# A change to a kernel

A Trainium2 kernel in Tile for eight cores. Each change is traced through the code before it is run; then its result is given, and at the end why.

## The inputs

From the reference program:

~~~python
kernel_name = 'mk_seq_preln_d1_jaxref_r8_ee266e'
~~~

The reference program's inputs, by name, type and shape, before any split over the cores:

~~~text
L0_attn_x: bfloat16 [16, 256, 256]
L0_attn_w_q_down: bfloat16 [192, 256]
L0_attn_q_norm_w: bfloat16 [192]
L0_attn_w_q_nope: bfloat16 [2048, 192]
L0_attn_w_q_rope: bfloat16 [1024, 192]
L0_attn_w_kv_down: bfloat16 [64, 256]
L0_attn_kv_norm_w: bfloat16 [64]
L0_attn_w_k_nope: bfloat16 [2048, 64]
L0_attn_w_v_up: bfloat16 [2048, 64]
L0_attn_w_k_rope: bfloat16 [64, 256]
L0_attn_w_o: bfloat16 [256, 2048]
L0_ffn_up_kernel: bfloat16 [256, 1024]
L0_ffn_up_bias: bfloat16 [1024]
L0_ffn_down_kernel: bfloat16 [1024, 256]
L0_ffn_down_bias: bfloat16 [256]
~~~

## The kernel

This version passes the check below.

~~~python
from contextlib import ExitStack
import numpy as np
import ml_dtypes
import concourse.bass as bass
import concourse.tile as tile
from concourse import mybir
from concourse.kernels.custom_comms.mesh import tile_mesh_allgather_device
from concourse.libnrt import PhysicalAddress, get_dma_mask_from_physical, logical_to_physical_core_id
ALL = ("core_a", "core_b", "hbm")
GROUPS = [list(range(8))]
F32 = mybir.dt.float32
BF = mybir.dt.bfloat16
I32 = mybir.dt.int32
U16 = mybir.dt.uint16
AF = mybir.ActivationFunctionType
OP = mybir.AluOpType
AX = mybir.AxisListType
SHIFT = 55.0
SCALE = 192.0 ** -0.5
def input_shard_spec():
    return {
        "L0_attn_x": (ALL, None, None),
        "L0_attn_w_v_up": (ALL, None),
        "L0_attn_w_o": (None, ALL),
        "L0_ffn_up_kernel": (None, ALL),
        "L0_ffn_down_kernel": (ALL, None),
    }
def _tables():
    inv = 1.0 / 10000.0 ** (np.arange(0, 64, 2, dtype=np.float32) / 64.0)
    fr = np.arange(256, dtype=np.float32)[:, None] * inv[None, :]
    cos, sin = np.cos(fr), np.sin(fr)
    q = np.stack([np.tile(cos.T, (4, 1)), np.tile(sin.T, (4, 1))], axis=1)
    k = np.stack([cos.reshape(2, 128, 32), sin.reshape(2, 128, 32)], axis=0)
    k = k.transpose(2, 1, 0, 3)
    k = np.ascontiguousarray(k).astype(np.float32).reshape(128, 128)
    first = np.concatenate([np.eye(128).astype(ml_dtypes.bfloat16).view(np.float32), k], axis=1)
    return np.ascontiguousarray(first), q.astype(ml_dtypes.bfloat16)
def kernel(tc, ins, outs):
    nc = tc.nc
    out = outs[0]
    x = ins["L0_attn_x"]
    cst_np, qtab_np = _tables()
    cst_d = nc.inline_tensor(cst_np, name="cst")
    qtab_d = nc.inline_tensor(qtab_np, name="qtab")
    with (
        tc.sbuf_pool(name="const", bufs=1) as cp,
        tc.sbuf_pool(name="work", bufs=2) as wk,
        ExitStack() as stack,
    ):
        early = ExitStack()
        banks = {}
        for name in ("o", "m0", "m1"):
            banks[name] = stack.enter_context(tc.psum_pool(name=f"ps_{name}", bufs=1))
        for name in ("s0", "s1", "s2", "s3"):
            banks[name] = early.enter_context(tc.psum_pool(name=f"ps_{name}", bufs=1))
        def C(shape, dt, name):
            return cp.tile(shape, dt, name=name)
        def bank(i, shape, dt, name):
            return banks[i].tile(shape, dt, name=name, tag="p")
        turn = [0]
        held = [None]
        def psm(shape, dt, name):
            turn[0] ^= 1
            return bank(held[0] or ("m1", "m0")[turn[0]], shape, dt, name)
        def pso(shape, dt, name):
            return bank("o", shape, dt, name)
        cst = C([128, 192], F32, "cst")
        ident = cst[:, 0:64].bitcast(BF)
        ktab = cst[:, 64:192].rearrange("p (t c d) -> p t c d", t=2, c=2)
        x_sb = C([128, 4, 256], BF, "x_sb")
        natq = C([96, 2, 256], BF, "natq")
        natk = C([128, 256], BF, "natk")
        wqp = C([128, 3104], BF, "wq")
        wq = wqp[:, 0:3072].rearrange("p (h e q) -> p h e q", h=8, e=2)
        wk_ = C([128, 8, 2, 64], BF, "wk_")
        wr = C([128, 8, 192], BF, "wr")
        qtab = C([128, 2, 256], BF, "qtab_sb")
        nw = C([128, 256], BF, "nw")
        upb = C([8, 128], BF, "upb")
        upw = C([128, 2, 128], BF, "upw")
        dnw = C([128, 256], BF, "dnw")
        wv = C([128, 2, 64], BF, "wv")
        wo = C([128, 2, 256], BF, "wo")
        dbias = C([128, 256], BF, "dbias")
        def row(name, n):
            return ins[name][:].rearrange("(a b) -> a b", a=1).broadcast_to([128, n])
        xr = x[:, :, :].rearrange("b (s p) h -> p (b s) h", p=128)
        nc.sync.dma_start(out=x_sb[:, 0:2, :], in_=xr[:, 0:2, :])
        nc.scalar.dma_start(out=cst[:], in_=cst_d[:, :])
        nc.sync.dma_start(out=natq[:], in_=ins["L0_attn_w_q_down"][:, :].rearrange("(a p) h -> p a h", p=96))
        nc.sync.dma_start(out=natk[0:64, :], in_=ins["L0_attn_w_kv_down"][:, :])
        nc.sync.dma_start(out=natk[64:128, :], in_=ins["L0_attn_w_k_rope"][:, :])
        nc.sync.dma_start(out=wr[:], in_=ins["L0_attn_w_q_rope"][:, :].rearrange("(r j) q -> r j q", j=8))
        nc.sync.dma_start(out=x_sb[:, 2:4, :], in_=xr[:, 2:4, :])
        nc.sync.dma_start(out=wq, in_=ins["L0_attn_w_q_nope"][:, :].rearrange("(h p e) q -> p h e q", p=128, e=2))
        nc.sync.dma_start(out=wk_[:], in_=ins["L0_attn_w_k_nope"][:, :].rearrange("(h p e) q -> p h e q", p=128, e=2))
        nc.gpsimd.dma_start(out=nw[:, 0:192], in_=row("L0_attn_q_norm_w", 192))
        nc.gpsimd.dma_start(out=nw[:, 192:256], in_=row("L0_attn_kv_norm_w", 64))
        nc.gpsimd.dma_start(out=dnw[:], in_=ins["L0_ffn_down_kernel"][:, :])
        nc.gpsimd.dma_start(out=upw[:], in_=ins["L0_ffn_up_kernel"][:, :].rearrange("(k p) f -> p k f", p=128))
        nc.sync.dma_start(out=qtab[:], in_=qtab_d[:, :, :])
        nc.sync.dma_start(out=wo[:], in_=ins["L0_attn_w_o"][:, :].rearrange("(k p) v -> p k v", p=128))
        nc.sync.dma_start(out=wv[:], in_=ins["L0_attn_w_v_up"][:, :].rearrange("(h v) l -> v h l", v=128))
        nc.sync.dma_start(out=upb[:], in_=ins["L0_ffn_up_bias"][:].rearrange("(a b) -> a b", a=8))
        nc.sync.dma_start(out=dbias[:], in_=row("L0_ffn_down_bias", 256))
        nshift = C([128, 1], F32, "nshift")
        eps5 = C([128, 1], F32, "eps5")
        eps6 = C([128, 1], F32, "eps6")
        nhalf = C([128, 4], F32, "nhalf")
        ones = C([128, 1], BF, "ones")
        kt_tok = C([128, 4, 129], BF, "kt_tok")
        st = C([128, 4, 6], F32, "st")
        mv = C([128, 4, 2], F32, "mv")
        rs1 = C([128, 4], F32, "rs1")
        xn = C([128, 4, 256], BF, "xn")
        xnT = C([128, 2, 512], BF, "xnT")
        cqT = C([96, 2, 512], BF, "cqT")
        Kp = C([128, 512], BF, "Kp")
        ss = C([128, 4, 2], F32, "ss")
        rr = C([128, 4, 2], F32, "rr")
        wT = C([128, 2, 320], BF, "wT")
        junk = C([128, 256], BF, "junk")
        R = C([96, 2, 2, 16, 4, 8], BF, "R")
        M = C([96, 2, 1024], BF, "M")
        vcol = C([128, 8], F32, "vcol")
        pack = C([128, 768], BF, "pack")
        pall = C([128, 8, 768], BF, "pall")
        heads, Qps, abs_, t1s, t3s = [], [], [], [], []
        for b in range(2):
            heads.append(C([128, 16, 256], BF, f"Qp{b}"))
            Qps.append(heads[b][:].rearrange("p (g h) q -> p h g q", h=4))
            abs_.append(C([128, 2, 4, 256], BF, f"ab{b}"))
            t1s.append(C([128, 4, 256], BF, f"t1{b}"))
            t3s.append(C([128, 4, 256], BF, f"t3{b}"))
        def rsqrt_cols(dst, src, n, eps):
            nc.vector.tensor_scalar(dst, src, eps, None, op0=OP.add)
            nc.gpsimd.tensor_tensor(dst, dst, nhalf[:, 0:n], op=OP.pow)
        def rsqrt_act(dst, src, n, eps):
            lt = wk.tile([128, n], F32, name="lt")
            nc.scalar.activation(lt[:], src, AF.Ln, bias=(eps5 if eps == 1e-5 else eps6)[:], scale=1.0)
            nc.scalar.activation(dst, lt[:], AF.Exp, scale=-0.5)
        def ln1_stats(b, parts=(0, 1)):
            for i in parts:
                t = 2 * b + i
                nc.vector.bn_stats(st[:, t, :], x_sb[:, t, :])
                nc.vector.bn_aggr(mv[:, t, :], st[:, t, :])
        def ln1_rsqrt(b):
            rsqrt_act(rs1[:, 2 * b:2 * b + 2], mv[:, 2 * b:2 * b + 2, 1], 2, 1e-5)
        def ln1_apply(b):
            for t in (2 * b, 2 * b + 1):
                nc.vector.tensor_scalar(xn[:, t, :], x_sb[:, t, :], mv[:, t, 0:1], rs1[:, t:t + 1], op0=OP.subtract, op1=OP.mult)
        def down_weights():
            for kk in range(2):
                p = bank(("s0", "s1")[kk], [128, 320], BF, "wTp")
                cs = slice(kk * 128, kk * 128 + 128)
                for a in range(2):
                    nc.tensor.transpose(p[:, a * 96:a * 96 + 96], natq[:, a, cs], ident[0:96, 0:96])
                nc.tensor.transpose(p[:, 192:320], natk[:, cs], ident)
                nc.scalar.copy(wT[:, kk, :], p[:])
        def x_transposed(b):
            p = bank("m0", [128, 2, 256], BF, "xnTp")
            for i in range(2):
                for kk in range(2):
                    nc.tensor.transpose(p[:, kk, i * 128:i * 128 + 128], xn[:, 2 * b + i, kk * 128:kk * 128 + 128], ident)
            nc.vector.tensor_copy(xnT[:, :, b * 256:b * 256 + 256], p[:])
        def proj_mm(b, bk):
            pr = pso([128, 2, 512], F32, "pr")
            prs = [pr[:, i, 0:256] for i in range(2)]
            pk = bank(bk, [128, 2, 64], F32, "prk")
            for i in range(2):
                t = 2 * b + i
                for kk in range(2):
                    nc.tensor.matmul(prs[i], lhsT=xnT[:, kk, t * 128:t * 128 + 128], rhs=wT[:, kk, 0:256], start=(kk == 0), stop=(kk == 1))
            for i in range(2):
                t = 2 * b + i
                for kk in range(2):
                    nc.tensor.matmul(pk[:, i, :], lhsT=xnT[:, kk, t * 128:t * 128 + 128], rhs=wT[:, kk, 256:320], start=(kk == 0), stop=(kk == 1))
            return prs, pk
        def proj_norm(b, prs):
            for i in range(2):
                t = 2 * b + i
                nc.scalar.activation(junk[:, 0:192], prs[i][:, 0:192], AF.Square, scale=192.0 ** -0.5, accum_out=ss[:, t, 0:1])
                nc.scalar.activation(junk[:, 192:256], prs[i][:, 192:256], AF.Square, scale=0.125, accum_out=ss[:, t, 1:2])
            s2 = ss[:, 2 * b:2 * b + 2, :].rearrange("p t c -> p (t c)")
            r2 = rr[:, 2 * b:2 * b + 2, :].rearrange("p t c -> p (t c)")
            rsqrt_act(r2, s2, 4, 1e-6)
        def rope_k(b, pk):
            m1 = wk.tile([128, 2, 2, 32], F32, name="m1")
            m2 = wk.tile([128, 2, 2, 32], F32, name="m2")
            for i in range(2):
                prk = pk[:, i, :].rearrange("p (a d) -> p a d", a=2)
                cosb = ktab[:, i, 0:1, :].broadcast_to([128, 2, 32])
                sinb = ktab[:, i, 1:2, :].broadcast_to([128, 2, 32])
                nc.vector.tensor_tensor(m1[:, i], prk, cosb, op=OP.mult)
                nc.vector.tensor_tensor(m2[:, i], prk, sinb, op=OP.mult)
            kk_ = kt_tok[:, 2 * b:2 * b + 2, :]
            nc.gpsimd.tensor_tensor(kk_[:, :, 0:32], m1[:, :, 0, :], m2[:, :, 1, :], op=OP.subtract)
            nc.gpsimd.tensor_tensor(kk_[:, :, 32:64], m1[:, :, 1, :], m2[:, :, 0, :], op=OP.add)
        cqs = [C([128, 192], BF, f"cq{t}") for t in range(4)]
        def latents_q(b, prs):
            for i in range(2):
                nc.vector.scalar_tensor_tensor(cqs[2 * b + i][:], prs[i][:, 0:192], rr[:, 2 * b + i, 0:1], nw[:, 0:192], op0=OP.mult, op1=OP.mult)
        def latents_qT(b, p2):
            for i in range(2):
                for c in range(2):
                    nc.tensor.transpose(p2[:, c, i * 128:i * 128 + 128], cqs[2 * b + i][:, c * 96:c * 96 + 96], ident)
            nc.vector.tensor_copy(cqT[:, :, b * 256:b * 256 + 256], p2[:])
        def latents_kv(b, prs):
            for i in range(2):
                t = 2 * b + i
                nc.vector.scalar_tensor_tensor(kt_tok[:, t, 64:128], prs[i][:, 192:256], rr[:, t, 1:2], nw[:, 192:256], op0=OP.mult, op1=OP.mult)
        def keys(b, p3):
            for i in range(2):
                nc.tensor.transpose(p3[:, i * 128:i * 128 + 128], kt_tok[:, 2 * b + i, 0:128], ident)
            nc.scalar.copy(Kp[:, b * 256:b * 256 + 256], p3[:])
        def rope_weights_mm(c, bk):
            pb = bank(bk, [96, 8, 128], BF, "pb")
            for j in range(8):
                nc.tensor.transpose(pb[:, j, :], wr[:, j, c * 96:c * 96 + 96], ident)
            return pb
        def rope_weights_out(c, a, pb, copy):
            sv = pb[:].rearrange("p j (h a d) -> p a h d j", h=16, a=2)
            copy(R[:, c, a], sv[:, a])
        def absorbed_weights(c, bk):
            pa = bk()
            for J in range(8):
                for e in range(2):
                    for h2 in range(2):
                        ps = slice(64 * h2, 64 * h2 + 64)
                        o = J * 384 + e * 192 + c * 96
                        nc.tensor.matmul(pa[h2][:, J * 64:J * 64 + 64], lhsT=wqp[ps, o:o + 128], rhs=wk_[ps, J, e, :], start=(e == 0), stop=(e == 1))
            Mv = M[:, c, :].rearrange("p (j h l) -> p j h l", j=8, h=2)
            for h2 in range(2):
                nc.scalar.copy(Mv[:, :, h2, :], pa[h2][0:96, :].rearrange("p (j l) -> p j l", j=8))
        def rope_mm(b, g, dst):
            bs = slice(b * 256, b * 256 + 256)
            for a in range(2):
                for c in range(2):
                    l = R[:, c, a, 4 * g:4 * g + 4].rearrange("p h d j -> p (h d j)")
                    nc.tensor.matmul(dst[:, a, :], lhsT=l, rhs=cqT[:, c, bs], start=(c == 0), stop=(c == 1))
            return dst
        def rope_out(b, g, dst):
            nc.scalar.copy(abs_[b][:, :, g, :], dst)
        def rope_rot(b, g2, eng=None, fast=False):
            gs = slice(2 * g2, 2 * g2 + 2)
            A, B = abs_[b][:, 0, gs, :], abs_[b][:, 1, gs, :]
            t1, t3 = t1s[b], t3s[b]
            cosb = qtab[:, 0:1, :].broadcast_to([128, 2, 256])
            sinb = qtab[:, 1:2, :].broadcast_to([128, 2, 256])
            t2 = wk.tile([128, 2, 256], BF, name="t2")
            t4 = wk.tile([128, 2, 256], BF, name="t4")
            Q = Qps[b]
            eng = eng or nc.vector
            def place(a, e, ta, tb, op):
                for h4 in range(4):
                    ps = slice(32 * h4, 32 * h4 + 32)
                    dst = Q[32 * a:32 * a + 32, h4, gs, :]
                    if h4 == 0:
                        e.tensor_tensor(ta[:, gs], ta[:, gs], tb[:], op=op)
                    (nc.gpsimd if fast and h4 % 2 else nc.sync).dma_start(out=dst, in_=ta[ps, gs])
            nc.vector.tensor_tensor(t1[:, gs], A, cosb, op=OP.mult)
            nc.vector.tensor_tensor(t2[:], B, sinb, op=OP.mult)
            place(0, nc.vector, t1, t2, OP.subtract)
            eng.tensor_tensor(t3[:, gs], B, cosb, op=OP.mult)
            eng.tensor_tensor(t4[:], A, sinb, op=OP.mult)
            place(1, eng, t3, t4, OP.add)
        def latent_mm(b, jj, dst):
            bs = slice(b * 256, b * 256 + 256)
            for j in range(2):
                J = jj * 2 + j
                for c in range(2):
                    nc.tensor.matmul(dst[:, j, :], lhsT=M[:, c, J * 128:J * 128 + 128], rhs=cqT[:, c, bs], start=(c == 0), stop=(c == 1))
            return dst
        def latent_out(b, jj, dst, copy):
            Q2 = Qps[b][:, :, jj, :].rearrange("p (j e) q -> p e j q", e=2)
            for e in range(2):
                copy(Q2[64:128, e], dst[64 * e:64 * e + 64])
        def latent_pair_out(b, p, dst, copy):
            Q2 = Qps[b][:, :, 2 * p:2 * p + 2, :].rearrange("p (j e) g q -> p e g j q", e=2)
            for e in range(2):
                copy(Q2[64:128, e], dst[64 * e:64 * e + 64])
        wt_ = C([128, 16, 32], BF, "wt_")
        wa = C([128, 16, 32], BF, "wa")
        qa = C([128, 16, 32], BF, "qa")
        hi = C([128, 512], BF, "hi")
        lo = C([128, 512], BF, "lo")
        lo2 = C([128, 512], BF, "lo2")
        g4 = C([128, 16, 32], BF, "g4")
        g5 = C([128, 4, 128], BF, "g5")
        sclb = C([128, 16], BF, "sclb")
        iscb = C([128, 16], BF, "iscb")
        g5f = g5[:].rearrange("p a b -> p (a b)").bitcast(U16)
        wtf = wt_[:].rearrange("p a b -> p (a b)").bitcast(U16)
        def quant_a():
            pq = bank("s0", [128, 4, 128], BF, "pq")
            for kk in range(2):
                nc.tensor.transpose(pq[:, 2 + kk, :], dnw[:, kk * 128:kk * 128 + 128], ident)
            for kk in range(2):
                nc.tensor.transpose(pq[:, kk, :], upw[:, kk, :], ident)
            nc.vector.tensor_copy(wt_[:].rearrange("p a b -> p (a b)"), pq[:].rearrange("p a b -> p (a b)"))
        amax = C([128, 16], F32, "amax")
        isc = C([128, 16], F32, "isc")
        p2e = C([128, 16], F32, "p2e")
        def quant_b():
            nc.vector.tensor_scalar(wa[:].rearrange("p a b -> p (a b)").bitcast(U16), wtf, 0x7FFF, None, op0=OP.bitwise_and)
            nc.vector.tensor_reduce(amax[:], wa[:], axis=AX.X, op=OP.max)
        def quant_b2():
            nc.vector.tensor_scalar(amax[:], amax[:], 1e-30, None, op0=OP.max)
            nc.vector.tensor_scalar(p2e[:].bitcast(I32), amax[:].bitcast(I32), 0x7F800000, None, op0=OP.bitwise_and)
            nc.vector.tensor_scalar(sclb[:], p2e[:], 0.25, None, op0=OP.mult)
            nc.vector.reciprocal(isc[:], sclb[:])
            nc.vector.tensor_copy(iscb[:], isc[:])
            nc.gpsimd.tensor_tensor(qa[:], wa[:], iscb[:].unsqueeze(2).broadcast_to([128, 16, 32]), op=OP.mult)
        def quant_c():
            qf = qa[:].rearrange("p a b -> p (a b)")
            nc.vector.tensor_scalar(lo[:], qf, 0.25, 0.5, op0=OP.is_ge, op1=OP.mult)
            nc.vector.tensor_scalar(lo2[:], qf, 0.75, 0.5, op0=OP.is_ge, op1=OP.mult)
            nc.vector.tensor_scalar(hi[:], qf, 1.0, None, op0=OP.max)
            nc.vector.tensor_scalar(hi[:].bitcast(U16), hi[:].bitcast(U16), 0x20, None, op0=OP.add)
            nc.vector.tensor_scalar(hi[:].bitcast(U16), hi[:].bitcast(U16), 0xFFC0, None, op0=OP.bitwise_and)
            nc.vector.tensor_scalar(hi[:], hi[:], 6.0, -1.0, op0=OP.min, op1=OP.add)
            nc.vector.tensor_scalar(g5f, wtf, 0x8000, None, op0=OP.bitwise_and)
            nc.gpsimd.tensor_tensor(lo[:], lo[:], lo2[:], op=OP.add)
            nc.gpsimd.tensor_tensor(hi[:], hi[:], lo[:], op=OP.add)
            nc.gpsimd.tensor_tensor(g4[:], hi[:].rearrange("p (a b) -> p a b", a=16), sclb[:].unsqueeze(2).broadcast_to([128, 16, 32]), op=OP.mult)
        def quant_sign():
            nc.vector.tensor_tensor(g5f, g5f, g4[:].rearrange("p a b -> p (a b)").bitcast(U16), op=OP.bitwise_or)
        def quant_d(pz):
            for kk in range(4):
                nc.tensor.transpose(pz[:, kk, :], g5[:, kk, :], ident)
            nc.vector.tensor_copy(pack[:, 0:512], pz[:].rearrange("p a b -> p (a b)"))
        woT = C([128, 2, 256], BF, "woT")
        def value_weights_a(pw):
            for h in range(2):
                for kk in range(2):
                    nc.tensor.transpose(pw[:, h, kk * 128:kk * 128 + 128], wo[:, kk, h * 128:h * 128 + 128], ident)
            nc.vector.tensor_copy(woT[:], pw[:])
        def value_weights_b(pn):
            nc.tensor.matmul(pn[0:64, :], lhsT=wv[:, 0, :], rhs=woT[:, 0, :], start=True, stop=True)
            nc.tensor.matmul(pn[64:128, :], lhsT=wv[:, 1, :], rhs=woT[:, 1, :], start=True, stop=True)
            nc.vector.tensor_copy(pack[:, 512:768], pn[:])
        def up_bias(vps):
            nc.tensor.transpose(vps[:], upb[:], ident[0:8, 0:8])
            nc.vector.tensor_copy(vcol[:], vps[:])
        warm = C([128, 512], BF, "warm")
        def keep_warm(n, bk="m1"):
            pwm = bank(bk, [128, 512], F32, "pwm")
            for _ in range(n):
                nc.tensor.matmul(pwm[:], lhsT=warm[:, 0:128], rhs=warm[:], start=True, stop=True)
        ET = mybir.EngineType
        stack.enter_context(tc.manual_schedule(engines={ET.PE, ET.Activation, ET.DVE, ET.Pool}))
        nc.scalar.preload_act_table_set("natural_log_exp_and_others")
        nc.vector.memset(warm[:], 0.0)
        nc.gpsimd.memset(ones[:], 1.0)
        nc.vector.memset(eps5[:], 1e-5)
        nc.vector.memset(eps6[:], 1e-6)
        nc.vector.memset(nshift[:], -SHIFT)
        nc.vector.memset(wqp[:, 3072:3104], 0.0)
        nc.gpsimd.memset(kt_tok[:, :, 128:129], 1.0)
        nc.gpsimd.memset(nhalf[:], -0.5)
        V = nc.vector.tensor_copy
        A = nc.scalar.copy
        HB = [128, 2, 256]
        keep_warm(5)
        ln1_stats(0)
        ln1_rsqrt(0)
        ln1_apply(0)
        down_weights()
        keep_warm(1)
        x_transposed(0)
        ln1_stats(1, (0,))
        pb0 = rope_weights_mm(0, "s2")
        prs0, pk0 = proj_mm(0, "s3")
        for a in range(2):
            rope_weights_out(0, a, pb0, V)
        ln1_stats(1, (1,))
        quant_a()
        pb1 = rope_weights_mm(1, "s1")
        proj_norm(0, prs0)
        for a in range(2):
            rope_weights_out(1, a, pb1, A)
        keep_warm(2)
        latents_q(0, prs0)
        latents_qT(0, bank("m0", [96, 2, 256], BF, "p2"))
        latents_kv(0, prs0)
        rope_k(0, pk0)
        ln1_rsqrt(1)
        r0 = rope_mm(0, 0, bank("s2", HB, F32, "pr2")[:])
        r1 = rope_mm(0, 1, bank("m1", HB, F32, "pr2")[:])
        rope_out(0, 0, r0)
        rope_out(0, 1, r1)
        def m_pair():
            t = pso([128, 2, 512], F32, "pa")
            return [t[:, 0], t[:, 1]]
        absorbed_weights(0, m_pair)
        quant_b()
        rope_rot(0, 0, fast=True)
        absorbed_weights(1, lambda: [bank(n, [128, 512], F32, "pa")[:] for n in ("s0", "s3")])
        keys(0, bank("s1", [128, 256], BF, "p3"))
        ln1_apply(1)
        value_weights_a(bank("m0", [128, 2, 256], BF, "pw"))
        r2 = rope_mm(0, 2, bank("s2", HB, F32, "pr2")[:])
        r3 = rope_mm(0, 3, bank("m1", HB, F32, "pr2")[:])
        l0 = latent_mm(0, 0, bank("s0", HB, F32, "pl")[:])
        l1 = latent_mm(0, 1, bank("s3", HB, F32, "pl")[:])
        latent_out(0, 0, l0, A)
        latent_out(0, 1, l1, A)
        rope_out(0, 2, r2)
        rope_out(0, 3, r3)
        x_transposed(1)
        quant_b2()
        prs1, pk1 = proj_mm(1, "m0")
        rope_k(1, pk1)
        rope_rot(0, 1, fast=True)
        early.close()
        ps_s_stack = ExitStack()
        ps_s = ps_s_stack.enter_context(tc.psum_pool(name="ps_s", bufs=2, reuse_waits="tile"))
        rl = C([128, 2, 4, 2, 4], F32, "rl")
        x2 = C([128, 4, 256], F32, "x2")
        xn2 = C([128, 4, 256], BF, "xn2")
        xn2T = C([128, 2, 512], BF, "xn2T")
        y = C([128, 4, 256], BF, "y")
        OT0 = C([128, 8, 256], BF, "OT0")
        OT1 = C([128, 8, 256], BF, "OT1")
        OTs = (OT0, OT1)
        Ps = {}
        Ons = {}
        def S(k, kt):
            b, g2, hp = k // 4, k % 4 // 2, k % 2
            if kt == 0:
                Ps[k] = wk.tile([128, 2, 2, 2, 256], BF, name="P", bufs=4)
            sc = ps_s.tile([128, 2, 512], F32, name="sc", tag="s")
            for i in range(2):
                nc.tensor.matmul(
                    sc[:, i, :].rearrange("p (g q) -> p g q", g=2), lhsT=Kp[:, b * 256 + kt * 128:b * 256 + kt * 128 + 128],
                    rhs=Qps[b][:, 2 * hp + i, 2 * g2:2 * g2 + 2, :],
                    start=True, stop=True,
                )
            nc.scalar.activation(Ps[k][:, kt].rearrange("p h g q -> p (h g q)"), sc[:].rearrange("p h q -> p (h q)"), AF.Exp, bias=nshift[:], scale=SCALE)
        def AV(k, alloc=None):
            b, P = k // 4, Ps[k]
            Ons[k] = wk.tile([128, 2, 4, 64], BF, name="On", bufs=3)
            o = (alloc or pso)([128, 2, 512], F32, "o")
            ov = o[:, :, 0:260].rearrange("p t (h l) -> p t h l", h=4)
            for qt in range(2):
                for gi in range(2):
                    for hi_ in range(2):
                        for kt in range(2):
                            nc.tensor.matmul(
                                ov[:, qt, 2 * gi + hi_, :], lhsT=P[:, kt, hi_, gi, qt * 128:qt * 128 + 128],
                                rhs=kt_tok[:, 2 * b + kt, 64:129], start=(kt == 0), stop=(kt == 1),
                            )
            r = rl[:, b, k % 4, :, :]
            nc.vector.reciprocal(r, ov[:, :, :, 64])
            nc.vector.tensor_tensor(Ons[k][:], ov[:, :, :, 0:64], r.unsqueeze(3).broadcast_to([128, 2, 4, 64]), op=OP.mult)
        def T(k, bk=None, copy=None):
            b, g2, hp = k // 4, k % 4 // 2, k % 2
            pt = bank(bk, [128, 2, 2, 128], BF, "pt") if bk else psm([128, 2, 2, 128], BF, "pt")
            for gi in range(2):
                for qt in range(2):
                    nc.tensor.transpose(pt[:, gi, qt, :], Ons[k][:, qt, 2 * gi:2 * gi + 2, :].rearrange("p h l -> p (h l)"), ident)
            OTv = OTs[b][:].rearrange("p (g h) q -> p g h q", h=2)
            (copy or V)(OTv[:, 2 * g2:2 * g2 + 2, hp, :], pt[:].rearrange("p j a q -> p j (a q)"))
        st2 = C([128, 4, 6], F32, "st2")
        mv2 = C([128, 4, 2], F32, "mv2")
        rs2 = C([128, 4], F32, "rs2")
        def oproj_mm(po, b, qt, J, first, last):
            nc.tensor.matmul(po, lhsT=OTs[b][:, J, qt * 128:qt * 128 + 128], rhs=pall[:, J, 512:768], start=first, stop=last)
        def residual_mm(po, b):
            for qt in range(2):
                nc.tensor.matmul(po[:, qt, :], lhsT=ident, rhs=x_sb[:, 2 * b + qt, :], start=(qt == 0), stop=False)
        def oproj_group(po, k):
            g2, hp = k % 4 // 2, k % 2
            for qt in range(2):
                for gi in range(2):
                    oproj_mm(po[:, qt, :], k // 4, qt, 4 * g2 + 2 * gi + hp, False, k % 4 == 3 and gi == 1 and qt == 1)
        def ln2_stats(b, po, rsqrt=rsqrt_cols):
            for qt in range(2):
                nc.vector.bn_stats(st2[:, 2 * b + qt, :], po[:, qt, :])
            for t in (2 * b, 2 * b + 1):
                nc.vector.bn_aggr(mv2[:, t, :], st2[:, t, :])
            rsqrt(rs2[:, 2 * b:2 * b + 2], mv2[:, 2 * b:2 * b + 2, 1], 2, 1e-5)
        def ln2_apply(b, po):
            for qt in range(2):
                t = 2 * b + qt
                nc.vector.tensor_scalar(xn2[:, t, :], po[:, qt, :], mv2[:, t, 0:1], rs2[:, t:t + 1], op0=OP.subtract, op1=OP.mult)
        def residual(b, po):
            nc.vector.tensor_tensor(x2[:, 2 * b:2 * b + 2, :], po[:], dbias[:].unsqueeze(1).broadcast_to([128, 2, 256]), op=OP.add)
        def ln2_T(b, bk):
            p = bank(bk, [128, 2, 256], BF, "xnTp2")
            for qt in range(2):
                for kk in range(2):
                    nc.tensor.transpose(p[:, kk, qt * 128:qt * 128 + 128], xn2[:, 2 * b + qt, kk * 128:kk * 128 + 128], ident)
            nc.vector.tensor_copy(xn2T[:, :, b * 256:b * 256 + 256], p[:])
        hTs = [C([128, 8, 256], BF, f"hT{b}") for b in range(2)]
        def up(b, f2, alloc):
            bs = slice(b * 256, b * 256 + 256)
            pu = alloc(HB, F32, "pu")
            for i in range(2):
                f = 2 * f2 + i
                for kk in range(2):
                    nc.tensor.matmul(pu[:, i, :], lhsT=pall[:, f, kk * 128:kk * 128 + 128], rhs=xn2T[:, kk, bs], start=(kk == 0), stop=(kk == 1))
            return pu
        def gelu(b, f2, pu):
            for i in range(2):
                f = 2 * f2 + i
                nc.scalar.activation(hTs[b][:, f, :], pu[:, i, :], AF.Gelu_apprx_tanh, bias=vcol[:, f:f + 1], scale=1.0)
        def down(b, pd, f2):
            for f in (2 * f2, 2 * f2 + 1):
                for qt in range(2):
                    nc.tensor.matmul(pd[:, qt, :], lhsT=hTs[b][:, f, qt * 128:qt * 128 + 128], rhs=pall[:, f, 256:512], start=(f == 0 and qt == 0), stop=(f == 7 and qt == 1))
        yalls = [C([128, 8, 256], BF, f"yall{t}") for t in range(4)]
        def finish(b, pd, qt):
            t = 2 * b + qt
            nc.vector.tensor_tensor(yalls[t][:, 0, :], pd[:, qt, :], x2[:, t, :], op=OP.add)
        S(0, 0)
        proj_norm(1, prs1)
        S(0, 1)
        latents_q(1, prs1)
        latents_kv(1, prs1)
        S(1, 0)
        l2 = latent_mm(0, 2, bank("m1", HB, F32, "pl")[:])
        l3 = latent_mm(0, 3, bank("m0", HB, F32, "pl")[:])
        latent_out(0, 2, l2, A)
        latent_out(0, 3, l3, A)
        latents_qT(1, pso([96, 2, 256], BF, "p2"))
        S(1, 1)
        r01 = pso([128, 2, 2, 256], F32, "pr2")
        for i in range(2):
            rope_mm(1, i, r01[:, i])
        quant_c()
        value_weights_b(bank("m0", [128, 256], F32, "pn"))
        nc.vector.tensor_copy(abs_[1][:, :, 0:2, :].rearrange("p a g q -> p g a q"), r01[:])
        S(2, 0)
        r2 = rope_mm(1, 2, bank("m1", HB, F32, "pr2")[:])
        r3 = rope_mm(1, 3, bank("m0", HB, F32, "pr2")[:])
        rope_out(1, 2, r2)
        quant_sign()
        S(2, 1)
        quant_d(pso([128, 4, 128], BF, "pz"))
        rope_out(1, 3, r3)
        rope_rot(1, 0, fast=True)
        AV(0)
        S(3, 0)
        l0 = latent_mm(1, 0, bank("m1", HB, F32, "pl")[:])
        l1 = latent_mm(1, 1, bank("m0", HB, F32, "pl")[:])
        latent_out(1, 0, l0, A)
        latent_out(1, 1, l1, A)
        tile_mesh_allgather_device(tc, pall[:], pack[:], "R p f -> S p R f", replica_groups=GROUPS)
        S(3, 1)
        keys(1, bank("m1", [128, 256], BF, "p3"))
        T(0, "m0")
        AV(1)
        rope_rot(1, 1)
        S(4, 0)
        l2 = latent_mm(1, 2, bank("m0", HB, F32, "pl")[:])
        latent_out(1, 2, l2, A)
        AV(2)
        T(1, "m1")
        S(4, 1)
        l3 = latent_mm(1, 3, bank("m0", HB, F32, "pl")[:])
        latent_out(1, 3, l3, A)
        AV(3)
        T(2, "m1")
        S(5, 0)
        up_bias(bank("m0", [128, 8], BF, "vps"))
        T(3, "m1")
        po0 = bank("m0", HB, F32, "po")
        residual_mm(po0, 0)
        S(5, 1)
        oproj_group(po0, 0)
        AV(4)
        S(6, 0)
        oproj_group(po0, 1)
        oproj_group(po0, 2)
        S(6, 1)
        T(4, "m1")
        oproj_group(po0, 3)
        AV(5)
        S(7, 0)
        ln2_stats(0, po0)
        T(5, "m1")
        S(7, 1)
        ln2_apply(0, po0)
        AV(6)
        ln2_T(0, "m1")
        AV(7, lambda shape, dt, name: ps_s.tile(shape, dt, name=name, tag="s"))
        ps_s_stack.close()
        for name in ("s0", "s1", "s2", "s3"):
            banks[name] = stack.enter_context(tc.psum_pool(name=f"ps_{name}b", bufs=1, reuse_waits="tile"))
        up_banks = (("s2", "s3", "s0", "s1"), ("s0", "s1", "s2", "s3"))
        def up_at(b, f2):
            return up(b, f2, lambda *a: bank(up_banks[b][f2], *a))
        T(6, "m1", A)
        us = [up_at(0, 0)]
        gelu(0, 0, us[0])
        po1 = pso([128, 2, 512], F32, "po")[:, 0, :].rearrange("p (t v) -> p t v", t=2)
        residual_mm(po1, 1)
        oproj_group(po1, 4)
        us += [up_at(0, 1)]
        gelu(0, 1, us[1])
        oproj_group(po1, 5)
        ok0 = C([128, 64], BF, "ok0")
        ok = C([128, 64], BF, "ok")
        okp = C([128, 1], BF, "okp")
        flag = C([1, 1], I32, "flag")
        rlf = rl[:].rearrange("p a b c d -> p (a b c d)")
        T(7, "m1")
        oproj_group(po1, 6)
        nc.gpsimd.tensor_scalar(ok0[:], rlf, 1e-36, None, op0=OP.is_ge)
        nc.vector.scalar_tensor_tensor(ok[:], rlf, 1e28, ok0[:], op0=OP.is_le, op1=OP.mult)
        nc.vector.tensor_reduce(okp[:], ok[:], axis=AX.X, op=OP.min)
        pf = bank("m1", [1, 1], F32, "pf")
        nc.tensor.matmul(pf[:], lhsT=okp[:], rhs=ones[:], start=True, stop=True)
        nc.vector.tensor_scalar(flag[:], pf[:], 127.5, None, op0=OP.is_lt)
        oproj_group(po1, 7)
        unsafe = nc.values_load(flag[0:1, 0:1], min_val=0, max_val=1, skip_runtime_bounds_check_because="a comparison's result is 0 or 1")
        with tc.If(unsafe != 0, preferred_fallthrough_block=False):
            pox = [po0, po1]
            for b in range(2):
                for qt in range(2):
                    nc.tensor.matmul(pox[b][:, qt, :], lhsT=ident, rhs=warm[:, 0:256], start=(qt == 0), stop=False)
            with tc.For_i(0, 8, 1) as J:
                for b in range(2):
                    Ox = wk.tile([128, 2, 2, 64], BF, name="Ox")
                    for e in range(2):
                        sc = bank("m1", HB, F32, "sx")
                        mx = wk.tile([128, 2], F32, name="mx")
                        dn = wk.tile([128, 2], F32, name="dn")
                        Px = wk.tile([128, 2, 256], BF, name="Px")
                        q = heads[b][:, bass.ds(J * 2 + e, 1), :].rearrange("p a q -> p (a q)")
                        for qt in range(2):
                            nc.tensor.matmul(sc[:, qt, :], lhsT=q[:, qt * 128:qt * 128 + 128], rhs=Kp[:, b * 256:b * 256 + 256], start=True, stop=True)
                        nc.vector.tensor_reduce(mx[:], sc[:], axis=AX.X, op=OP.max)
                        nc.vector.tensor_scalar(mx[:], mx[:], -SCALE, None, op0=OP.mult)
                        for qt in range(2):
                            nc.scalar.activation(Px[:, qt, :], sc[:, qt, :], AF.Exp, bias=mx[:, qt:qt + 1], scale=SCALE, accum_out=dn[:, qt:qt + 1])
                        nc.vector.reciprocal(dn[:], dn[:])
                        PxT = wk.tile([128, 2, 256], BF, name="PxT")
                        px = bank("s0", [128, 2, 256], BF, "px")
                        for qt in range(2):
                            for kt in range(2):
                                nc.tensor.transpose(px[:, kt, qt * 128:qt * 128 + 128], Px[:, qt, kt * 128:kt * 128 + 128], ident)
                        nc.vector.tensor_copy(PxT[:], px[:])
                        ox = bank("s1", [128, 2, 64], F32, "ox")
                        for qt in range(2):
                            for kt in range(2):
                                nc.tensor.matmul(ox[:, qt, :], lhsT=PxT[:, kt, qt * 128:qt * 128 + 128], rhs=kt_tok[:, 2 * b + kt, 64:128], start=(kt == 0), stop=(kt == 1))
                        nc.vector.tensor_tensor(Ox[:, :, e, :], ox[:], dn[:].unsqueeze(2).broadcast_to([128, 2, 64]), op=OP.mult)
                    OTx = wk.tile([128, 256], BF, name="OTx")
                    px = bank("s2", [128, 256], BF, "px")
                    for qt in range(2):
                        nc.tensor.transpose(px[:, qt * 128:qt * 128 + 128], Ox[:, qt].rearrange("p e l -> p (e l)"), ident)
                    nc.vector.tensor_copy(OTx[:], px[:])
                    for qt in range(2):
                        nc.tensor.matmul(pox[b][:, qt, :], lhsT=OTx[:, qt * 128:qt * 128 + 128], rhs=pall[:, bass.ds(J, 1), 512:768].rearrange("p a v -> p (a v)"), start=False, stop=False)
            for b in range(2):
                for qt in range(2):
                    nc.tensor.matmul(pox[b][:, qt, :], lhsT=ident, rhs=x_sb[:, 2 * b + qt, :], start=False, stop=(qt == 1))
            ln2_stats(0, pox[0], rsqrt_act)
            ln2_apply(0, pox[0])
            ln2_T(0, "s3")
            for f2 in range(2):
                gelu(0, f2, up_at(0, f2))
        ln2_stats(1, po1)
        ln2_apply(1, po1)
        for f2 in (2, 3):
            gelu(0, f2, up_at(0, f2))
        pd0 = bank("m1", HB, F32, "pd")
        for f2 in range(4):
            down(0, pd0, f2)
        ln2_T(1, "s3")
        us = [up_at(1, f2) for f2 in range(4)]
        for f2 in range(4):
            gelu(1, f2, us[f2])
        residual(0, po0)
        residual(1, po1)
        shared = [yl[:, 1:8] for yl in yalls]
        with tc.collective(replica_groups=GROUPS, shared_outs=shared, sems=4) as tcc:
            def collect(b, qt):
                t = 2 * b + qt
                yl = yalls[t]
                for arm in tc.SwitchCoreId([ET.Pool, ET.SP], n=128):
                    rank = arm.logical % 8
                    home = arm.logical - rank
                    def phys(r):
                        return logical_to_physical_core_id(home + r, arm.node_id_4, trn_type="TRN2")
                    root = phys(0)
                    if rank:
                        pa = PhysicalAddress.from_phys(root, node_id=arm.node_id_4)
                        tcc.remote_dma(
                            yl[:, rank], yl[:, 0], remote_sem=tcc.sems[t], pid=pa.pnc, routing_id=pa.rid,
                            dma_engine_mask=get_dma_mask_from_physical(arm.pa.phys, root),
                        )
                    else:
                        if t == 0:
                            tcc.wait_entry_barrier(synchronizes=shared)
                        total = sum(bin(get_dma_mask_from_physical(phys(r), root)).count("1") for r in range(1, 8))
                        tcc.wait_inc(tcc.sems[t], total, acquire=[yl[:, 1:8]])
                        nc.sync.dma_start(out=out[b::2, qt * 128:qt * 128 + 128, :].rearrange("r p h -> p r h"), in_=yl[:])
            for qt in range(2):
                finish(0, pd0, qt)
                collect(0, qt)
            pd1 = bank("m0", HB, F32, "pd")
            for f2 in range(4):
                down(1, pd1, f2)
            for qt in range(2):
                finish(1, pd1, qt)
                collect(1, qt)
~~~

## The check

Each version is built for the chip and then run in the instruction-level simulator with its race detector on. The run must end, and the outputs must be finite and agree with the reference within bounds. A version can fail by a data race, a semaphore race, a deadlock, NaN or inf, wrong values, a read of memory that it has not written, or a refusal by the build. The simulator fills memory that was never written with NaN and refuses most reads of bytes that still belong to an earlier tile. Tile gives a tile its slot at its first write; tiles of one tag take their slots in the order in which the code first writes them, while other ready work may be reordered; a deadlock over slots is found when the kernel is built.

## Change 1, to the kernel above

~~~diff
--- before.py
+++ after.py
@@ -540,73 +540,69 @@
         quant_d(pso([128, 4, 128], BF, "pz"))
         rope_out(1, 3, r3)
         rope_rot(1, 0, fast=True)
-        AV(0)
         S(3, 0)
         l0 = latent_mm(1, 0, bank("m1", HB, F32, "pl")[:])
+        AV(0)
         l1 = latent_mm(1, 1, bank("m0", HB, F32, "pl")[:])
         latent_out(1, 0, l0, A)
         latent_out(1, 1, l1, A)
         tile_mesh_allgather_device(tc, pall[:], pack[:], "R p f -> S p R f", replica_groups=GROUPS)
+        keys(1, bank("m1", [128, 256], BF, "p3"))
         S(3, 1)
-        keys(1, bank("m1", [128, 256], BF, "p3"))
+        S(4, 0)
         T(0, "m0")
         AV(1)
         rope_rot(1, 1)
-        S(4, 0)
         l2 = latent_mm(1, 2, bank("m0", HB, F32, "pl")[:])
         latent_out(1, 2, l2, A)
+        S(4, 1)
+        T(1, "m1")
         AV(2)
-        T(1, "m1")
-        S(4, 1)
         l3 = latent_mm(1, 3, bank("m0", HB, F32, "pl")[:])
         latent_out(1, 3, l3, A)
+        S(5, 0)
         AV(3)
         T(2, "m1")
-        S(5, 0)
+        S(5, 1)
         up_bias(bank("m0", [128, 8], BF, "vps"))
         T(3, "m1")
         po0 = bank("m0", HB, F32, "po")
         residual_mm(po0, 0)
-        S(5, 1)
         oproj_group(po0, 0)
+        S(6, 0)
         AV(4)
-        S(6, 0)
         oproj_group(po0, 1)
-        oproj_group(po0, 2)
         S(6, 1)
         T(4, "m1")
+        oproj_group(po0, 2)
+        S(7, 0)
+        AV(5)
         oproj_group(po0, 3)
-        AV(5)
-        S(7, 0)
+        S(7, 1)
         ln2_stats(0, po0)
         T(5, "m1")
-        S(7, 1)
+        AV(6)
         ln2_apply(0, po0)
-        AV(6)
-        ln2_T(0, "m1")
         AV(7, lambda shape, dt, name: ps_s.tile(shape, dt, name=name, tag="s"))
         ps_s_stack.close()
         for name in ("s0", "s1", "s2", "s3"):
             banks[name] = stack.enter_context(tc.psum_pool(name=f"ps_{name}b", bufs=1, reuse_waits="tile"))
-        up_banks = (("s2", "s3", "s0", "s1"), ("s0", "s1", "s2", "s3"))
+        up_banks = ("s0", "s1", "s3", "m1")
         def up_at(b, f2):
-            return up(b, f2, lambda *a: bank(up_banks[b][f2], *a))
-        T(6, "m1", A)
-        us = [up_at(0, 0)]
-        gelu(0, 0, us[0])
-        po1 = pso([128, 2, 512], F32, "po")[:, 0, :].rearrange("p (t v) -> p t v", t=2)
+            return up(b, f2, lambda *a: bank(up_banks[f2], *a))
+        po1 = bank("s2", HB, F32, "po")
         residual_mm(po1, 1)
         oproj_group(po1, 4)
-        us += [up_at(0, 1)]
-        gelu(0, 1, us[1])
         oproj_group(po1, 5)
+        T(6, "m1", A)
+        ln2_T(0, "s3")
+        T(7, "m1")
+        oproj_group(po1, 6)
         ok0 = C([128, 64], BF, "ok0")
         ok = C([128, 64], BF, "ok")
         okp = C([128, 1], BF, "okp")
         flag = C([1, 1], I32, "flag")
         rlf = rl[:].rearrange("p a b c d -> p (a b c d)")
-        T(7, "m1")
-        oproj_group(po1, 6)
         nc.gpsimd.tensor_scalar(ok0[:], rlf, 1e-36, None, op0=OP.is_ge)
         nc.vector.scalar_tensor_tensor(ok[:], rlf, 1e28, ok0[:], op0=OP.is_le, op1=OP.mult)
         nc.vector.tensor_reduce(okp[:], ok[:], axis=AX.X, op=OP.min)
@@ -660,20 +656,19 @@
             ln2_stats(0, pox[0], rsqrt_act)
             ln2_apply(0, pox[0])
             ln2_T(0, "s3")
-            for f2 in range(2):
-                gelu(0, f2, up_at(0, f2))
         ln2_stats(1, po1)
         ln2_apply(1, po1)
-        for f2 in (2, 3):
+        for f2 in range(4):
             gelu(0, f2, up_at(0, f2))
-        pd0 = bank("m1", HB, F32, "pd")
+        pd0 = pso([128, 2, 512], F32, "pd")[:, 0, :].rearrange("p (t v) -> p t v", t=2)
+        for f2 in range(2):
+            down(0, pd0, f2)
+        residual(0, po0)
+        ln2_T(1, "m0")
         for f2 in range(4):
+            gelu(1, f2, up_at(1, f2))
+        for f2 in range(2, 4):
             down(0, pd0, f2)
-        ln2_T(1, "s3")
-        us = [up_at(1, f2) for f2 in range(4)]
-        for f2 in range(4):
-            gelu(1, f2, us[f2])
-        residual(0, po0)
         residual(1, po1)
         shared = [yl[:, 1:8] for yl in yalls]
         with tc.collective(replica_groups=GROUPS, shared_outs=shared, sems=4) as tcc:
~~~

### Trace

1. Hunks in diff order.
 - Attention stretch: `AV(0)` goes between the `latent_mm` calls into `m1` and `m0`. `keys(1, ...)` goes before `S(3, 1)`. The `S(4..7, ...)` calls come earlier against `AV`, `T` and `oproj_group`. Tags `P` (bufs=4), `On` (bufs=3), `s` (bufs=2) and banks `o`, `m0`, `m1` are touched.
 - Tail of attention: `ln2_T(0, ...)` moves from `m1` to `s3`. `up_banks` becomes `("s0", "s1", "s3", "m1")` for both batches. `po1` moves from bank `o` to `bank("s2", HB, F32, "po")`. The early `up_at`/`gelu` calls of batch 0 go.
 - End of the `tc.If`: its two `gelu(0, f2, up_at(0, f2))` calls go.
 - After the `If`: all four batch-0 up/gelu steps run there, `pd0` moves from `m1` to `o`, `residual(0, po0)` moves up, `ln2_T(1, ...)` uses `m0`, and `down(0, ...)` is split in two.

2. Does an earlier `S` find a free `P` slot? `Ps[k] = wk.tile(..., name="P", bufs=4)` needs the readers of P(k-4), which are in `AV(k-4)`. First trip: `S(4, 0)` follows `AV(0)`. Middle: `S(5, 0)` follows `AV(1)`, and `S(6, 0)` follows `AV(2)`. Last: `S(7, 0)` follows `AV(3)`, which is printed right after `S(5, 0)`. All four are in order on the manually scheduled engines.

3. Is the `On` tag (bufs=3) in order? `AV(k)` needs `T(k-3)`. `AV(3)` has `T(0)` before it. `AV(4)` has `T(1)`, `AV(5)` has `T(2)`, `AV(6)` has `T(3)`, and `AV(7)` has `T(4)`. Every T(k) also follows its AV(k): T(1) after AV(1), T(4) after AV(4), T(5) after AV(5). T(6) and T(7) come after the new pools open. No cycle arises here.

4. Does `S(4, 0)` read keys or queries not yet written? It reads `Kp[:, 256:384]` and `Qps[1][:, 0:2, 0:2, :]`. The keys come from `keys(1, ...)`, two lines above. The rope halves for g 0 and 1 come from `rope_rot(1, 0, fast=True)`. Partitions 64 to 127 come from `latent_out(1, 0, ...)` and `latent_out(1, 1, ...)`. `rope_rot(1, 1)` writes only g 2:4, so passing over it is harmless. `S(6, 0)` needs g 2:4, and `rope_rot(1, 1)` and both `latent_out(1, 2/3)` stand before it. Reads are covered.

5. Are `m0` and `m1` in order through this stretch? m1: l0, evacuated by `latent_out(1, 0, l0, A)`; then the p3 of keys; then T(1) to T(5). m0: l1, T(0), l2, l3, vps, then `po0`. `po0` holds m0 until its last reader. From `po0 = bank("m0", HB, F32, "po")` to `residual(0, po0)` no printed line takes m0, since the old `ln2_T(0, "m1")` now uses s3. After `residual(0, po0)` comes `ln2_T(1, "m0")`, then `pd1`. PE reaches those transposes after `down(0, pd0, 0)` and `down(0, pd0, 1)`, and DVE has the residual before the xn2T copy. That chain moves forward.

6. Does `pd0` in `o` get a free slot? `o` was last taken by AV(6), which the DVE reads of `ov` release. `po1` no longer sits there, so `o` is free. The shape [128,2,512] F32 is 4 KiB, two banks, as before, and the view takes the first of them.

7. Do the s-banks open cleanly? `ps_s` has two slots of two banks each. Sixteen `sc` tiles and the o tile of AV(7) make 17 takings. All are read before their release, and the new pools use `reuse_waits="tile"`. `residual_mm(po1, 1)` writes s2 after those releases, whose readers (an Exp on ScalarE or the AV(7) reads on VectorE) are already issued. No cycle.

8. How long does `po1` occupy s2, and who else takes s2 meanwhile? The pool is `tc.psum_pool(name=f"ps_{name}b", bufs=1, ...)`, and `bank` always passes `tag="p"`: one slot. The first write of `po1` is `residual_mm(po1, 1)`. Later accesses are the `oproj_group(po1, 4..7)` calls, the matmuls on `pox[1]` inside the `If`, `ln2_stats(1, po1)`, `ln2_apply(1, po1)` and finally `residual(1, po1)` near the end. The release of the tile depends on all of these.
 Inside the `If`, the loop body falls between the two hunks and is unchanged: `px = bank("s2", [128, 256], BF, "px")`, first written by `nc.tensor.transpose(px[:, qt * 128:...], Ox[:, qt]..., ident)`. It asks for the same slot of the same tag.

9. Run it by hand for J=0, b=0. The transpose into px (s2) cannot be given the slot until `po1` is released. `po1` is released after `residual(1, po1)`. That call follows the whole `If`, and within the loop the b=1 matmul `nc.tensor.matmul(pox[b][:, qt, :], ...)` also writes `po1`, behind px on PE. So px waits for po1's last access, and po1's last access waits for px. b=1 and J=7 meet the same obstacle.
 In the earlier version the reopened s2 held only `us[0]` ahead of the `If`, and its last reader `gelu(0, 0, us[0])` came before the `If` too, while `po1` was in `o`. Nothing in the diff renames px or moves `po1` off s2.

10. Does it matter that `unsafe` may be 0 at run time? The branch is traced and its tiles are given slots when the kernel is built, whatever the flag turns out to be. The cycle therefore exists in the build, and slot deadlocks are found there.

11. Remaining places. Inside the `If`, `sx` in m1 follows `pf`, read by the flag comparison; `px` in s0 and `ox` in s1 have no live tile, since the early `up_at` calls are gone. `ln2_T(0, "s3")` in the branch follows the outer one, whose DVE copy has released s3. After it, up 0 to 3 of batch 0 take s0, s1, s3, m1, and for its slot each batch-1 `up_at` waits only for a batch-0 gelu issued earlier. `down(0, pd0, 2)` and `down(0, pd0, 3)` read hT0 after those gelus. `rl` is complete before the `ok0` test, since AV(7) precedes it. These close.

12. Weighing: the orders of `P`, `On`, `m0`, `m1`, `o` and the data reads hold. The one fault is the single slot of s2, asked for by `px` while `po1` is live across it. It is certain on every schedule, because both the PE order and the tag order are fixed by the code. No race or wrong value can be met earlier, because the build comes first. The forecast is that the build will report a deadlock over the s2 slot.

Verdict before the run: it deadlocks (chance of passing: 4 in 100).

### Result

The version deadlocked.

~~~text
concourse.bass_interp.DeadlockException: Deadlock detected!
Tile px_1105 (needed by I-1106, InstMatmult from kernel.py::649) is waiting for a slot of tag 'p' of pool 'ps_s2b' (bufs=1); all of that tag's slots are held by po_984.
If the tiles on a line above must be live at the same time, raise bufs= for their tag or give some of them another tag.
Core 0, ins I-1107, InstMatmult from kernel.py::649 deadlocked waiting for instruction I-1106, InstMatmult from kernel.py::649 to start in instruction I-1107
Core 0, ins I-1108, InstTensorCopy from kernel.py::650 deadlocked waiting for instruction I-1107, InstMatmult from kernel.py::649 to complete in instruction I-1108
Core 0, ins I-1108, InstTensorCopy from kernel.py::650 deadlocked waiting for instruction I-1106, InstMatmult from kernel.py::649 to complete in instruction I-1108
Core 0, ins I-1109, InstMatmult from kernel.py::652 deadlocked waiting for instruction I-1108, InstTensorCopy from kernel.py::650 to complete in instruction I-1109
Core 0, ins I-1109, InstMatmult from kernel.py::652 deadlocked waiting for instruction I-1107, InstMatmult from kernel.py::649 to start in instruction I-1109
Core 0, ins I-1110, InstMatmult from kernel.py::652 deadlocked waiting for instruction I-1108, InstTensorCopy from kernel.py::650 to complete in instruction I-1110
Core 0, ins I-1110, InstMatmult from kernel.py::652 deadlocked waiting for instruction I-1109, InstMatmult from kernel.py::652 to start in instruction I-1110
Core 0, ins I-1116, InstMatmult from kernel.py::629 deadlocked waiting for instruction I-1110, InstMatmult from kernel.py::652 to start in instruction I-1116
Core 0, ins I-1117, InstMatmult from kernel.py::629 deadlocked waiting for instruction I-1116, InstMatmult from kernel.py::629 to start in instruction I-1117
Core 0, ins I-1118, InstTensorReduce from kernel.py::630 deadlocked waiting for instruction I-1117, Inst
~~~

## Trying a fix

Steps 8 and 9 found it: px_1105 is the branch's px, po_984 is po1, and both want the one slot of ps_s2b. po1 must stay live, so px has to move; s3 has no live tile throughout the loop.

~~~diff
--- before.py
+++ after.py
@@ -645,5 +645,5 @@
                         nc.vector.tensor_tensor(Ox[:, :, e, :], ox[:], dn[:].unsqueeze(2).broadcast_to([128, 2, 64]), op=OP.mult)
                     OTx = wk.tile([128, 256], BF, name="OTx")
-                    px = bank("s2", [128, 256], BF, "px")
+                    px = bank("s3", [128, 256], BF, "px")
                     for qt in range(2):
                         nc.tensor.transpose(px[:, qt * 128:qt * 128 + 128], Ox[:, qt].rearrange("p e l -> p (e l)"), ident)
~~~

In s3 the order becomes the outer ln2_T(0) tile, px for each batch, the branch's ln2_T(0) tile, then the up tiles. Each is evacuated before the next needs the slot, and none spans the loop. The 512 bytes per partition fit one bank, and the PSUM total stays at 8 banks. The remaining risk is a second fault hidden in the reordered attention stretch or the tail; recounting m0, m1, o, P and On shows none. Chance of passing: 88 in 100.

The patched version passed the check.

The run confirms that the move to s3 clears the slot cycle and that the build and the simulated run end within bounds; the patched version was not run on a chip, and the result does not say whether the branch ran. The patch cures the fault for the check and takes back no line of the change. The last px now shares s3 with the `ln2_T(0, "s3")` tiles. Bank s0 or s1, also idle by then, looks possible too.

## Why change 1 failed

The deciding rule comes from the code and the build's report: with `bufs=1` and `bank` always passing `tag="p"`, a bank's pool holds one live tile, and a later tile waits for the last access of the earlier one. Before the change `po1` stood in `o`, from which the branch takes no tile, and the only earlier tile of the reopened s2, `us[0]`, had its last reader, `gelu(0, 0, us[0])`, before the branch.

On a chip. The build stops while the instructions are being ordered, so no program exists and nothing reaches a chip.

The trace in hindsight. Steps 8 and 9 decided it, and they hold: they name the tag, the single slot, both tiles and the accesses of `po1` behind `px`. Step 10 rightly places the cycle in the build. Two reasons given elsewhere are wrong, though what they support holds. Step 5 says that no line takes m0 while `po0` is live because the old `ln2_T(0, "m1")` now uses s3, but that call took m1, never m0; m0 stays free of other tiles because every line in that stretch takes another bank. Step 11 says that s0 and s1 are free for the loop because the early `up_at` calls are gone, but by the old `up_banks` those calls took s2 and s3; s0 and s1 are free because no line takes them between the reopening of the pools and the branch.

The patched version changes only the bank of that `px` and passes, so the check found no fault in the orders that steps 2 to 7 and 11 closed. No run tested those hunks one by one.

To carry over. When a long-lived tile moves to another tag with a single slot, such as a bank here, list every later tile taken from that tag before the long-lived tile's last access, including those in unchanged conditional branches and loops between the hunks.
